# A change to a kernel

A Trainium2 kernel in raw Bass. Each change is traced through the code before it is run; then its result is given, and at the end why.

## The inputs

From the reference program:

~~~python
kernel_name = 'mk_adaln_d1_jaxref_r8_7fcaa9'
~~~

The reference program's inputs, by name, type and shape:

~~~text
L0_attn_x: float32 [8, 256, 256]
L0_attn_W_qkv: float32 [8192, 256]
L0_attn_W_z: float32 [4096, 256]
L0_attn_W_b: float32 [32, 256]
L0_attn_W_a: float32 [32, 256]
L0_attn_conv_w: float32 [8192, 4]
L0_attn_dt_bias: float32 [32]
L0_attn_A_log: float32 [32]
L0_attn_norm_w: float32 [128]
L0_attn_W_out: float32 [256, 4096]
L0_ffn_w_gate: float32 [256, 1024]
L0_ffn_w_up: float32 [256, 1024]
L0_ffn_w_down: float32 [1024, 256]
L0_c: float32 [8, 256]
L0_wmod: float32 [256, 1536]
~~~

## The kernel

This version passes the check below. Parts that the changes do not touch are left out, as marked.

~~~python
from collections import namedtuple
from contextlib import ExitStack
import concourse.bass as bass
from concourse import mybir
ALU = mybir.AluOpType
ACT = mybir.ActivationFunctionType
AXX = mybir.AxisListType.X
F32 = mybir.dt.float32
F16 = mybir.dt.float16
P = 128
HP = P // 2
B, T, C = 8, 256, 256
# ... lines 13 to 16 left out
CK = C // P
BG = 2
NB = B // BG
CH = T // P
TL = BG * CH
TOK = BG * T
U = TL * PV
NT = B * CH
STEPS = NK * NB
LOOP = 2 * NB
LEVELS = (2, 4, 8, 16, 32, 64)
NL = len(LEVELS)
# ... lines 29 to 38 left out
W_SCALE = 64.0
Y_SCALE = P ** 0.5 / (2.0 * W_SCALE * W_SCALE)
# ... lines 41 to 44 left out
def adaln_deltanet_ffn(nc, x, wh, nw, wba, dtb, alog, wgate, wup, wdown, cT, wmod, out):
    with ExitStack() as ctx:
        def sb(name, shape, dt=F32):
            return ctx.enter_context(nc.sbuf_tensor(name, shape, dt))
        S = {}
        def sig(name):
            if name not in S:
                S[name] = ctx.enter_context(nc.semaphore(name))
            return S[name]
        def need(eng, name, count):
            if count <= 0:
                return
            eng.wait_ge(sig(name), count)
        bank = [ctx.enter_context(nc.psum_tensor(f"bank{i}", [P, 512], F32)) for i in range(8)]
# ... lines 59 to 72 left out
        y_acc = sb("y_acc", [P, NT, C])
# ... lines 74 to 81 left out
        kn = sb("kn", [P, 2, TL, P])
# ... lines 83 to 90 left out
        at, e_raw = ae[:, 0], ae[:, 1]
        lt, gt = at[:, 0], at[:, 1]
        e_b = sb("e_b", [P, U, P + 1])
        b_le = sb("b_le", [P, U, P])
        pt = sb("pt", [P, 2, U, P])
# ... lines 96 to 114 left out
        def flat(ap):
            return ap.rearrange("p u s -> p (u s)")
# ... lines 117 to 123 left out
        setup_pt = pt[:].rearrange("p r u s -> p (r u s)")
        wmod_late = flat(e_raw)
        def wmod_cols(kk, i):
            if kk == 0:
                return setup_pt[:, i * C:i * C + C]
            return setup_pt[:, (6 + i) * C:(7 + i) * C] if i < 2 else wmod_late[:, (i - 2) * C:(i - 1) * C]
        small = b_le[:].rearrange("p u s -> p (u s)")
        wba_sb = small[:, 0:CK * 2 * NV].rearrange("p (k h) -> p k h", k=CK)
# ... lines 132 to 134 left out
        cT_sb = small[:, 256:256 + CK * B].rearrange("p (k b) -> p k b", k=CK)
        c_th = small[:, 272:272 + CK * B].rearrange("p (k b) -> p k b", k=CK)
        silu_c = f_small[:, 0:CK * B].rearrange("p (k b) -> p k b", k=CK)
# ... lines 138 to 141 left out
        gate_raw, g_abs = (flat(tt[0:B])[:, i * 2 * C:i * 2 * C + 2 * C].rearrange("p (h c) -> p h c", h=2) for i in range(2))
        gate_rows, g_sign = (flat(go[0:B])[:, i * 2 * C:i * 2 * C + 2 * C].rearrange("p (h c) -> p h c", h=2) for i in range(2))
# ... lines 144 to 146 left out
        log_coarse, log_fine = (sol[:, i].rearrange("p (b h t v) -> p b t h v", b=NB, t=TL, v=PV) for i in (1, 2))
        rank_parts = inv[:].rearrange("p r u s -> p (r u s)").rearrange("p (b k s) -> p b k s", b=NB, k=RANK)
        rank_store = nc.dram_tensor("rank_store", (P, NB, RANK, P), F16, kind="Internal").ap()
        def rank_rows(r, side):
            return (moving, standing)[side][HP:HP + 2 * RANK, r].rearrange("p u s -> p (u s)")
        gate_store = nc.dram_tensor("gate_store", (B, 2 * C), F32, kind="Internal").ap()
        wg_raw = w_raw[:, 0:WCOLS]
        cc_flat = cc[:].rearrange("p i t -> p (i t)")
        wu_raw = cc_flat
        wd_sb = ae[:].rearrange("p i u s -> p (i u s)").rearrange("p (f c) -> p f c", c=C)
        wg_parts = [w16[:, 0, a].rearrange("p (k n) -> p k n", k=CK) for a in range(2)]
        wu_flat = [moving[:].rearrange("p r u s -> p (r u s)"), yl[:, 0:2].rearrange("p l u s -> p (l u s)")]
# ... lines 159 to 165 stand in the diff
        f_gate = flat(b_le[:])
        f_h = [flat(e_b[:])[:, 0:1024], kn[:].rearrange("p r t s -> p (r t s)")]
        f_s = [o[:].rearrange("p t v d -> p (t v d)"), flat(osq[:]), flat(zth[:]), flat(zg[:])]
        f_adj, f_part, f_keep = (yl[:, i].rearrange("p u s -> p (u s)").rearrange("p (i n) -> p i n", i=PLANES)
                                 for i in (2, 3, 4))
        f_two = flat(yl[:, 5])[:, 0:512].rearrange("p (i n) -> p i n", i=2)
        yo = [sol[:, 4][:, 0:C], sol[:, 4][:, C:2 * C]]
# ... lines 173 to 176 left out
        x_t = x.rearrange("(n t p) c -> n p t c", p=P, t=TL)
# ... lines 178 to 180 left out
        def head(s):
            return s.hp * 2 + s.i // NB
        def blk(s):
            return s.i % NB
        def par(s):
            return (s.i // NB) % 2
# ... lines 187 to 193 left out
        def over_tiles(ap):
            return ap.unsqueeze(1).unsqueeze(1).broadcast_to([P, TL, PV, P])
# ... lines 196 to 225 left out
        def _(sp):
            sp.dma_start(cT_sb, cT).then_inc(sig("x_dma_0"), 16)
            sp.dma_start(x_in[0], x_t[0]).then_inc(sig("x_dma_0"), 16)
            sp.dma_start(setup_pt[:, 0:2 * C], wmod[:, 0, 0:2 * C]).then_inc(sig("cond_dma"), 16)
            sp.dma_start(setup_pt[:, 6 * C:8 * C], wmod[:, 1, 0:2 * C]).then_inc(sig("cond_dma"), 16)
            sp.dma_start(x_in[1], x_t[1]).then_inc(sig("x_dma_1"), 16)
            sp.dma_start(w_raw[:, 0:ZCOL], wh[0][:, 0:ZCOL]).then_inc(sig("w_dma"), 16)
            for b in range(2, NB):
                sp.dma_start(x_in[b], x_t[b]).then_inc(sig(f"x_dma_{b}"), 16)
# ... lines 235 to 239 left out
            sp.dma_start(setup_pt[:, 2 * C:6 * C], wmod[:, 0, 2 * C:]).then_inc(sig("setup_dma"), 16)
            sp.dma_start(wmod_late, wmod[:, 1, 2 * C:]).then_inc(sig("setup_dma"), 16)
# ... lines 242 to 250 left out
            def load_rank(n):
                need(sp, "e_ps", (n - 1) * 2)
                hp_, b_ = n // NB, n % NB
# ... lines 254 to 260 left out
            sp.dma_start(gate_store, gate_rows.rearrange("p h c -> p (h c)")).then_inc(sig("gate_dma"), 16)
            for n in range(2, STEPS):
                load_rank(n)
                if n % NB == 0 and n // NB + 1 < NK:
                    load_weights(n // NB + 1, n // NB + 1)
            sp.wait_ge(sig("w_lo"), NK * 4)
            sp.wait_ge(sig("wc"), NK)
# ... lines 268 to 277 stand in the diff
            sp.wait_ge(sig("ql"), STEPS)
# ... lines 279 to 285 stand in the diff
            sp.wait_ge(sig("ah"), STEPS)
            sp.wait_ge(sig("eb"), STEPS)
# ... lines 288 to 302 stand in the diff
                sp.wait_ge(sig(f"out_dma_{i}"), NT // 2 * 16)
        @block.gpsimd
        def _(pool):
# ... lines 306 to 343 left out
            def layernorm_rstd(b):
                ts = slice(b * TL, b * TL + TL)
                pool.wait_ge(sig("ln_aggr"), (b + 1) * TL)
                gp.tensor_tensor(ve[:, ts], mv[:, ts, 1], eps[:, 0:TL], ALU.add).then_inc(sig("ln_eps"), 1)
# ... lines 348 to 356 left out
            gp.memset(e_b[:], 0.0).then_inc(cst, 1)
# ... lines 358 to 389 left out
            def scaled_low(s):
                n = N(s)
                need(pool, "ush", n + 1)
                gp.tensor_tensor(us16[:, 1], us, us16[:, 0], ALU.subtract).then_inc(sig("usl"), 1)
# ... lines 394 to 407 left out
            def decay_beta(s):
# ... lines 409 to 413 left out
                gp.tensor_tensor(e_b[:, :, 1:P + 1], e_raw, b_le[:], ALU.mult).then_inc(sig("eb"), 1)
            def gate_output(s):
                n = N(s)
                need(pool, "zg", n * 2 + 2)
                need(pool, "oo", n + 1)
                need(pool, "o0", n + 1)
                need(pool, "oss", n + 1)
                gp.tensor_tensor(flat(osq[:]), o[:].rearrange("p t v d -> p (t v d)"), flat(zg[:]),
                                 ALU.mult).then_inc(sig("zo"), 1)
            def low_half(s):
# ... lines 424 to 426 left out
                gp.tensor_tensor(a_lo[:, ring(s)], at, a_hi[:], ALU.subtract).then_inc(sig("al"), 1)
            def output_scale(s):
                n = N(s)
                need(pool, "oss", n + 1)
                need(pool, "osc", n * 2)
                need(pool, "n2m", n + 1)
                gp.tensor_tensor(osc[:, 0], oss[:], n2m[:, blk(s), 1].unsqueeze(2).broadcast_to([P, TL, PV]),
                                 ALU.add).then_inc(sig("osc"), 1)
                need(pool, "osc", n * 2 + 1)
                need(pool, "go", n)
                gp.tensor_tensor(osc[:, 1].rearrange("p t v -> p (t v)"), osc[:, 0].rearrange("p t v -> p (t v)"),
                                 mhalf[:, 0:U], ALU.pow).then_inc(sig("osc"), 1)
            def scaled_output(s):
                n = N(s)
                need(pool, "osc", n * 2 + 2)
                need(pool, "zo", n + 1)
                need(pool, "gt_ps", n * 2)
                if n == 0:
                    pool.wait_ge(sig("gate_dma"), 32)
                gp.tensor_tensor(go[:], osq[:],
                                 osc[:, 1].rearrange("p t v -> p (t v)").unsqueeze(2).broadcast_to([P, U, P]),
                                 ALU.mult).then_inc(sig("go"), 1)
            def unit_system(s):
                n = N(s)
                need(pool, "at", n + 1)
                need(pool, "h_ps", (n - 1) * 2)
                gp.affine_select(out=a1[:, ring(s)], in_=at, compare_op=ALU.not_equal, fill=1.0, base=0,
                                 pattern=[[0, U], [1, P]], channel_multiplier=-1).then_inc(sig("a1"), 1)
            def first_inverse(s):
                n = N(s)
                need(pool, "a1", n + 1)
                need(pool, "tm_ps", (n - 1) * 2)
                gp.tensor_tensor(invT[:, ring(s)], maskT1[:].unsqueeze(1).broadcast_to([P, U, P]), a1[:, ring(s)],
                                 ALU.mult).then_inc(sig("it"), 1)
# ... lines 461 to 467 stand in the diff
                r_ = slice(j % 8, j % 8 + 1)
                gp.tensor_tensor(f_ve[:, r_], f_mv[:, j % 8, 1:2], eps[:, 0:1], ALU.add).then_inc(sig("ln_eps"), 1)
                pool.wait_ge(sig("ln_eps"), NB + j + 1)
                gp.tensor_tensor(f_rstd[:, r_], f_ve[:, r_], mhalf[:, 0:1], ALU.pow).then_inc(sig("ln_rstd"), 1)
            def hidden_low(j):
                b, ts = j // TL, slice(j % TL * P, j % TL * P + P)
                pool.wait_ge(sig("f_hi"), j + 1)
                gp.tensor_tensor(h16[:, 1, :, b, ts], h_f[:, j % 4], h16[:, 0, :, b, ts], ALU.subtract).then_inc(sig("f_lo"), 1)
            def add_residual(j):
                pool.wait_ge(sig("yo_mul"), j + 1)
                gp.tensor_tensor(yo[j % 2], yo[j % 2], y_acc[:, j], ALU.add).then_inc(sig("yo_ready"), 1)
            def body(s0, s1, s2, s3):
                if s3:
                    gate_output(s3)
# ... lines 482 to 487 stand in the diff
                    low_half(s1)
                if s2:
                    scaled_low(s2)
                if s0:
                    queries_low(s0)
                if s3:
                    scaled_output(s3)
                if s0:
                    split_weights(s0)
                    if N(s0) > 0:
                        key_norm(s0)
                    masked_beta(s0)
# ... lines 500 to 522 stand in the diff
            all_steps(pool, body, last_bodies)
            for u in range(UNITS):
                if u >= 3:
                    add_residual(u - 3)
                if 0 < u < NT - 3:
                    hidden_low(u + 3)
                if u + 5 < NT:
                    add_input(u + 5)
# ... lines 531 to 534 left out
        def _(pe):
# ... lines 536 to 540 left out
            def modulation_columns(dst, kinds):
                for k in range(CK):
                    for i_, i in enumerate(kinds):
                        for kk in range(CK):
                            ins = m(dst[:, (k * 2 + i_) * B:(k * 2 + i_ + 1) * B], wmod_cols(kk, i)[:, k * P:k * P + P],
                                    silu_c[:, kk, :], start=(kk == 0), stop=(kk == CK - 1))
# ... lines 547 to 549 left out
            modulation_columns(bank[7][:, 288:320], (0, 1))
            def turn_input(b):
# ... lines 552 to 554 left out
                for k in range(CK):
                    need(pe, "hT", ((b - 2) * CK + k + 1) * BG)
                    for t in range(TL):
                        ins = tr(bank[b % 2 * 2 + k][:, t * P:t * P + P], xn[b % 2][:, t, k * P:k * P + P], ident[:])
                    ins.then_inc(sig("xnT_ps"), 1)
            def gate_products(b):
                pe.wait_ge(sig("hT"), (b + 1) * CK * BG)
# ... lines 562 to 570 left out
            m(bank[7][:, 256:256 + 2 * NV], ones[0:1, :], rows).then_inc(sig("rows_ps"), 1)
            pe.wait_ge(sig("rows_upper"), NL)
# ... lines 573 to 590 left out
            pe.wait_ge(sig("hT"), NB * CK * BG)
            def rank_sums():
                pe.wait_ge(sig("g_log"), 3 + 2 * NB)
# ... lines 594 to 599 left out
            def decay_sums():
# ... lines 601 to 605 left out
                m(bank[7][:], gt[:], gl).then_inc(sig("cum_ps"), 1)
# ... lines 607 to 612 left out
            def project(i, s):
# ... lines 614 to 617 left out
                split_product(bP[i % 2][:],
                              [[weights(s, a, c * QCOLS + i * P, c * QCOLS + i * P + P) for a in range(2)] for c in range(CK)],
                              [[h16[:, a, c, blk(s), :] for a in range(2)] for c in range(CK)]).then_inc(sig("proj_ps"), 1)
# ... lines 621 to 627 left out
            def z_rows(h, s):
# ... lines 629 to 634 left out
                ins.then_inc(sig("z_ps"), 1)
# ... lines 636 to 659 left out
            def turn_normed(s):
# ... lines 661 to 663 left out
                ins.then_inc(sig("knt_ps"), 1)
# ... lines 665 to 830 left out
            def body(s0, s1, s2, s3):
# ... lines 832 to 884 left out
                if s0:
                    need(pe, "vv", N(s0) * 2)
# ... lines 887 to 910 left out
                if s2:
                    second_output(s2)
                if s1:
# ... lines 914 to 919 stand in the diff
                    level_left(4, s1)
                    level_right(4, s1)
                if s3:
# ... lines 923 to 927 left out
                    key_query(s0)
                    key_key(s0)
                if s1:
# ... lines 931 to 945 stand in the diff
                for k in range(CK):
                    c_ = (j % 2) * C + k * P
                    ins = tr(bk[:, c_:c_ + P], xn_f[:, j % 8, k * P:k * P + P], ident[:])
                ins.then_inc(sig("f_xnT_ps"), 1)
            def expand(bk, parts, u):
                b, q, hh = u // TL, u // 2, u % 2
                ts = slice(q % BG * T, q % BG * T + T)
                for p_ in range(PLANES):
                    cols_ = slice(p_ * C + hh * P, p_ * C + hh * P + P)
                    ins = split_product(bk[p_ // 2][:, (p_ % 2) * T:(p_ % 2) * T + T],
                                        [[parts[a][:, k, cols_] for a in range(2)] for k in range(CK)],
                                        [[h16[:, a, k, b, ts] for a in range(2)] for k in range(CK)])
                    if p_ % 2:
                        yield ins
            def gate(u):
# ... lines 961 to 969 stand in the diff
                need(pe, "f_silu", (u - 1) * 2)
                for ins in expand(bank[2 + u % 2 * 2:4 + u % 2 * 2], wg_parts, u):
                    ins.then_inc(sig("gate_ps"), 1)
# ... lines 973 to 979 stand in the diff
            def down_part(j, hh, first, last):
                bk = bank[j % 2] if j >= NT - 4 else bank[0]
                u = j // 2 * 2 + hh
# ... lines 983 to 988 left out
                for p_ in range(PLANES):
                    ins = m(bk[:, (j % 2) * C:(j % 2) * C + C], s_[:, p_, j % 2 * P:j % 2 * P + P], wd_sb[:, 2 * p_ + hh, :],
# ... lines 991 to 996 left out
            def last_bodies(s0, s1, s2, s3):
                if not s2:
                    gate(1)
# ... lines 1000 to 1027 stand in the diff
                if 0 < u and u + 1 < UNITS:
                    gate(u + 1)
                    up(u + 1)
                if 0 < u < NT - 3:
                    turn_hidden(u + 3)
# ... lines 1033 to 1038 left out
        def _(act):
# ... lines 1040 to 1056 left out
            for b in range(NB):
                for k in range(CK):
                    act.wait_ge(sig("xnT_ps"), b * CK + k + 1)
                    for g in range(BG):
                        s_ = b * BG + g
                        A(hT[:, b, k, g * T:g * T + T], bank[b % 2 * 2 + k][:, g * T:g * T + T], ACT.Identity,
                          scale=modT[:, k * 6 + 1, s_:s_ + 1], bias=modT[:, k * 6, s_:s_ + 1]).then_inc(sig("hT"), 1)
                act.wait_ge(sig("hT"), (b + 1) * CK * BG)
# ... lines 1065 to 1072 left out
            A(expA, bank[7][:, 256 + NV:256 + 2 * NV], ACT.Exp).then_inc(sig("rows_ready"), 1)
            A(dtb_b, bank[7][:, 256:256 + NV], ACT.Copy).then_inc(sig("rows_ready"), 1)
# ... lines 1075 to 1079 left out
            def rank_high():
                for i in range(2):
                    act.wait_ge(sig("cum_ps"), i + 1)
                    A(rank_parts[:, :, 2 * i], bank[4 + i][:].rearrange("p (b s) -> p b s", s=P), ACT.Copy).then_inc(sig("logs_read"), 1)
            def level_start():
                act.wait_ge(sig("same_ps"), 1)
                for u in range(U):
                    A(yl[:, :, u], ident16[:].unsqueeze(1).broadcast_to([P, NL, P]), ACT.Copy).then_inc(sig("yl_ready"), 1)
            def gates_kept():
                act.wait_ge(sig("mod_ps"), 1)
                A(gate_raw, bank[4][0:B, :].rearrange("p (h c) -> p h c", h=2), ACT.Copy).then_inc(sig("mod_copied"), 1)
# ... lines 1091 to 1129 left out
            def keys_normed(s):
# ... lines 1131 to 1134 left out
                for t in range(TL):
                    A(kn[:, ring(s), t], bB[0][:, t * P:t * P + P], ACT.Copy, scale=rn[:, t:t + 1]).then_inc(sig("kn"), 1)
# ... lines 1137 to 1147 left out
            def cross_kept(s):
# ... lines 1149 to 1152 left out
                A(kx16[:, ring(s), 0].rearrange("p g i s -> p (g i) s"), grid(bB[1]), ACT.Copy,
                  scale=1.0 / KQ_SCALE).then_inc(sig("kx"), 1)
            def values_turned(p_, s):
# ... lines 1156 to 1159 left out
                A(v[:, ring(s), :, p_], grid(bB[p_]), ACT.Copy).then_inc(sig("vv"), 1)
# ... lines 1161 to 1165 left out
            def high_half(s):
# ... lines 1167 to 1169 left out
                A(a_hi[:], at, ACT.Copy).then_inc(sig("ah"), 1)
            def inverse_odds(s):
# ... lines 1172 to 1175 left out
                A(odds(inv[:, ring(s)]), ident16[:].rearrange("p (b h) -> p b h", h=2)[:, :, 1].unsqueeze(1)
                  .broadcast_to([P, U, HP]), ACT.Copy).then_inc(sig("io"), 1)
            def inverse_left(l, s):
                need(act, "left_ps", N(s) * NL + l + 1)
                A(lefts(inv[:, ring(s)], l), halves(bL[0], l), ACT.Copy).then_inc(sig("x_ready"), 1)
            def inverse_right(l, s):
                need(act, "right_ps", N(s) * NL + l + 1)
                need(act, "left_ps", N(s) * NL + l + 1)
                A(rights(invT[:, ring(s)], l), halves(bL[1], l), ACT.Copy).then_inc(sig("xt_ready"), 1)
            def level_rows_last(s):
# ... lines 1186 to 1189 left out
                A(yl[HP:P, YL, :, 0:HP], bL[0][HP:P, :].rearrange("p (u s) -> p u s", s=HP), ACT.Copy,
                  scale=-1.0).then_inc(sig("yt"), 1)
# ... lines 1192 to 1220 left out
            def first_output(s):
# ... lines 1222 to 1224 left out
                A(o[:].rearrange("p (g c) v d -> p g c (v d)", c=CH)[:, :, 0, :],
                  bS[0][:].rearrange("p (g n) -> p g n", g=BG), ACT.Copy).then_inc(sig("o0"), 1)
# ... lines 1227 to 1247 left out
            def z_tanh(h, s):
                n = N(s)
                need(act, "z_ps", n * 2 + h + 1)
# ... lines 1251 to 1258 left out
            def gate_weights_high():
                act.wait_ge(sig("w_dma"), (NK + 1) * 16)
                need(act, "y_ps", (STEPS - NB) * 2)
                need(act, "z_ps", (STEPS - NB) * 2)
# ... lines 1263 to 1265 left out
            def up_weights_high(lo, hi):
                act.wait_ge(sig("wu_dma"), 16)
                need(act, "e_ps", STEPS * 2)
                for q in range(lo, hi):
                    qs_ = slice(q * 512, q * 512 + 512)
                    A(wu_flat[0][:, qs_], wu_raw[:, qs_], ACT.Copy, scale=W_SCALE).then_inc(sig("w_hi"), 1)
            def hidden_turned(j):
                b, g, ts = j // TL, j // CH, slice(j % TL * P, j % TL * P + P)
                act.wait_ge(sig("f_xnT_ps"), j + 1 if j >= TL else (j // 2 + 1) * 2)
                need(act, "f_lo", j - 3)
# ... lines 1276 to 1283 stand in the diff
                      bias=modT[:, k * 6 + 3, g:g + 1]).then_inc(sig("f_hT"), 1)
                act.wait_ge(sig("f_hT"), (j + 1) * CK)
                A(h16[:, 0, :, b, ts], h_f[:, j % 4], ACT.Copy).then_inc(sig("f_hi"), 1)
            def gate_silu(u):
                if u == 0:
                    act.wait_ge(sig("f_w_lo"), 8)
                    act.wait_ge(sig("eb"), STEPS)
                need(act, "f_h", u * 2)
                for hf in range(2):
                    act.wait_ge(sig("gate_ps"), u * 2 + hf + 1)
                    A(f_gate[:, hf * 512:hf * 512 + 512], bank[2 + u % 2 * 2 + hf][:], ACT.Silu,
                      scale=1.0 / W_SCALE).then_inc(sig("f_silu"), 1)
# ... lines 1296 to 1299 left out
            def body(s0, s1, s2, s3):
# ... lines 1301 to 1364 left out
                        level_start()
                    keys_normed(s0)
                if s2:
# ... lines 1368 to 1373 stand in the diff
                    inverse_left(4, s1)
                    inverse_right(4, s1)
                    level_rows_last(s1)
# ... lines 1377 to 1380 left out
                    z_tanh(1, s1)
                if s0:
                    high_half(s0)
# ... lines 1384 to 1409 stand in the diff
            for u in range(UNITS):
                if u + 1 < UNITS:
                    gate_silu(u + 1)
                if 0 < u < NT - 3:
                    hidden_turned(u + 3)
# ... lines 1415 to 1417 left out
        def _(dve):
            V = nc.vector
            def silu_condition():
                dve.wait_ge(sig("silu_c"), 1)
                V.tensor_scalar(c_th, c_th, 1.0, 0.5, ALU.add, ALU.mult).then_inc(sig("silu_c"), 1)
# ... lines 1423 to 1431 left out
            def layernorm(b):
                dve.wait_ge(sig("ln_rstd"), b + 1)
                need(dve, "xnT_ps", (b - 1) * CK)
# ... lines 1435 to 1438 left out
            def modulation(part, src):
                modT_k = modT[:].rearrange("p (k m) b -> p k m b", m=6)
                dve.wait_ge(sig("modT_ps"), part + 1)
                V.tensor_copy(modT_k[:, :, 3 * part:3 * part + 2],
                              src.rearrange("p (k i b) -> p k i b", k=CK, i=2)).then_inc(sig("modT_copied"), 1)
                dve.wait_ge(sig("modT_copied"), part + 1)
                plus = modT_k[:, :, 3 * part + 1]
                V.tensor_scalar(plus, plus, 1.0, None, ALU.add).then_inc(sig("modT_ready"), 1)
            def level_masks():
                dve.wait_ge(sig("same_ps"), 1)
                dve.wait_ge(sig("same_ends"), 2)
                V.tensor_copy(same[:, 1:5].rearrange("p l s -> p (l s)"), bank[6][:]).then_inc(sig("same_ready"), 1)
                V.tensor_copy(same[:, 5:7].rearrange("p l s -> p (l s)"), bank[7][:, 0:2 * P]).then_inc(sig("same_ready"), 1)
                dve.wait_ge(sig("same_ready"), 2)
                V.tensor_tensor(mask[:], same[:, 0:7], same[:, 1:8], ALU.subtract).then_inc(sig("mask_steps"), 1)
            def level_masks_diagonal():
                dve.wait_ge(sig("mask_steps"), 3)
                V.tensor_tensor(mask[:], mask[:], ident16[:].unsqueeze(1).broadcast_to([P, 7, P]), ALU.add).then_inc(sig("mask_done"), 1)
# ... lines 1457 to 1460 left out
            def guard_gates():
# ... lines 1462 to 1465 left out
                V.tensor_scalar(g_sign, g_sign, -1.0, None, ALU.add).then_inc(sig("gate_rows"), 1)
# ... lines 1467 to 1470 left out
            def decay_columns():
                dve.wait_ge(sig("ba_ps"), NB)
                for i in range(2):
                    V.tensor_copy(ba[:, 8 * i:8 * i + 8], bank[4 + i][:].rearrange("p (t h) -> p t h", h=2 * NV)).then_inc(sig("ba_done"), 1)
# ... lines 1475 to 1477 left out
                V.tensor_tensor(av, av, dtb_b.unsqueeze(1).broadcast_to([P, NT, NV]), ALU.add).then_inc(sig("ba_done"), 1)
# ... lines 1479 to 1481 left out
            def decay_logs():
                dve.wait_ge(sig("ba_exp"), 2)
                V.tensor_scalar(ba_one, ba_one, 1.0, None, ALU.add).then_inc(sig("ba_done"), 1)
                dve.wait_ge(sig("ba_done"), 5)
                dve.wait_ge(sig("ba_exp"), 3)
                V.tensor_tensor(ba_dt, ba_dt, ba_neg, ALU.add).then_inc(sig("ba_done"), 1)
# ... lines 1488 to 1493 left out
                V.tensor_scalar(log_part, glog, LOG_GRID, None, ALU.add).then_inc(sig("g_log"), 1)
                dve.wait_ge(sig("g_log"), 3)
                five = lambda ap: ap.rearrange("p (b t) (h v) -> p b t h v", t=TL, v=PV)
                for b in range(NB):
                    V.tensor_scalar(log_coarse[:, b], five(log_part)[:, b], -LOG_GRID, None,
                                    ALU.add).then_inc(sig("g_log"), 1)
                dve.wait_ge(sig("g_log"), 3 + NB)
# ... lines 1501 to 1531 left out
            def convolve(i, j, s):
# ... lines 1533 to 1539 left out
                V.scalar_tensor_tensor(dst, src, wc[:, par(s), i, 3 - j:4 - j], dst, ALU.mult,
                                       ALU.add).then_inc(sig(f"conv{i}"), 1)
            def squared_norms(i, s):
                n = N(s)
                need(dve, f"sq{i}", n + 1)
                V.tensor_reduce(n2[:, blk(s), i], sq[:, i], AXX, ALU.add).then_inc(sig("n2"), 1)
# ... lines 1546 to 1557 left out
            def cross_low(s):
                need(dve, "kx", N(s) + 1)
                V.scalar_tensor_tensor(kx16[:, ring(s), 1].rearrange("p g i s -> p (g i) s"), grid(bB[1]), 1.0 / KQ_SCALE,
                                       kx16[:, ring(s), 0].rearrange("p g i s -> p (g i) s"), ALU.mult,
                                       ALU.subtract).then_inc(sig("kxl"), 1)
            def decayed_keys(s):
# ... lines 1564 to 1568 left out
                V.tensor_tensor(at.rearrange("p (t v) s -> p t v s", v=PV),
                                e_b[:, :, 0:P].rearrange("p (t v) s -> p t v s", v=PV),
                                grid(bB[0]).unsqueeze(2).broadcast_to([P, TL, PV, P]), ALU.mult).then_inc(sig("at"), 1)
            def decayed_queries(s):
# ... lines 1573 to 1576 left out
                V.tensor_tensor(pt[:, ring(s)].rearrange("p (t v) s -> p t v s", v=PV),
                                e_b[:, :, 1:P + 1].rearrange("p (t v) s -> p t v s", v=PV),
                                grid(bB[1]).unsqueeze(2).broadcast_to([P, TL, PV, P]), ALU.mult).then_inc(sig("pt"), 1)
            def first_inverse(s):
# ... lines 1581 to 1583 left out
                V.tensor_tensor(evens(inv[:, ring(s)]), bB[0][:].rearrange("p (u b) -> p u b", u=U),
                                mask[:, 0].rearrange("p (b h) -> p b h", h=2)[:, :, 0].unsqueeze(1).broadcast_to([P, U, HP]),
                                ALU.mult).then_inc(sig("iv"), 1)
# ... lines 1587 to 1604 left out
            def second_rest(s):
                n = N(s)
                need(dve, "ks_ps", n + 1)
                if n == 0:
                    dve.wait_ge(sig("cols_ready"), COLS_READY)
                need(dve, "u1_ps", n)
                for g in range(BG):
                    for p_ in range(PV):
                        c_, t = (g * PV + p_) * P, 2 * g + 1
                        V.scalar_tensor_tensor(rr[:, c_:c_ + P], bS[1][:, c_:c_ + P],
                                               col(NEGP, s, t, p_), v[:, ring(s), t, p_],
                                               ALU.mult, ALU.add).then_inc(sig("rr"), 1)
            def second_output(s):
# ... lines 1618 to 1622 left out
                V.tensor_tensor(o[:].rearrange("p (g c) v d -> p g c (v d)", c=CH)[:, :, 1, :],
                                bS[0][:].rearrange("p (g n) -> p g n", g=BG), qs.rearrange("p (g n) -> p g n", g=BG),
                                ALU.add).then_inc(sig("oo"), 1)
            def output_sums(s):
                n = N(s)
                need(dve, "osq", n + 1)
                need(dve, "osc", (n - 1) * 2 + 1)
                V.tensor_reduce(oss[:].rearrange("p t v -> p (t v)"), osq[:], AXX, ALU.add).then_inc(sig("oss"), 1)
            def z_gate(h, s):
# ... lines 1632 to 1634 left out
                V.scalar_tensor_tensor(zg[:, 2 * h:2 * h + 2].rearrange("p t d -> p (t d)"),
                                       zth[:, 2 * h:2 * h + 2].rearrange("p t d -> p (t d)"), 1.0, bP[h][:],
                                       ALU.add, ALU.mult).then_inc(sig("zg"), 1)
            def output_low(h, s):
                n = N(s)
                need(dve, "gh", n * 2 + h + 1)
                V.scalar_tensor_tensor(goT16[:, 1, 4 * h:4 * h + 4], grid(bP[h]), nw_sb[:, 0:1],
                                       goT16[:, 0, 4 * h:4 * h + 4], ALU.mult, ALU.subtract).then_inc(sig("gw"), 1)
            def add_output(h, s):
                n = N(s)
                need(dve, "y_ps", n * 2 + h + 1)
                dst = y_acc[:, blk(s) * TL + 2 * h:blk(s) * TL + 2 * h + 2].rearrange("p t c -> p (t c)")
                if head(s) == 0:
                    V.tensor_copy(dst, bP[h][:]).then_inc(sig("ya"), 1)
                else:
                    need(dve, "ya", (n - NB) * 2 + h + 1)
                    V.tensor_tensor(dst, dst, bP[h][:], ALU.add).then_inc(sig("ya"), 1)
            def gate_weights_low(q):
                dve.wait_ge(sig("w_hi"), NK * 8 + q + 1)
                qs_ = slice(q * 512, q * 512 + 512)
                V.scalar_tensor_tensor(w16[:, 0, 1, qs_], wg_raw[:, qs_], W_SCALE, w16[:, 0, 0, qs_], ALU.mult,
                                       ALU.subtract).then_inc(sig("f_w_lo"), 1)
            def up_weights_low(q):
                dve.wait_ge(sig("w_hi"), NK * 8 + 4 + q + 1)
                need(dve, "left_ps", STEPS * NL)
                need(dve, "right_ps", STEPS * NL)
                qs_ = slice(q * 512, q * 512 + 512)
                V.scalar_tensor_tensor(wu_flat[1][:, qs_], wu_raw[:, qs_], W_SCALE, wu_flat[0][:, qs_], ALU.mult,
# ... lines 1663 to 1670 stand in the diff
                need(dve, "ln_rstd", NB + j - 7 if j > 7 else 0)
                V.bn_stats(f_stats[:, j % 8], y_acc[:, j]).then_inc(sig("ln_stats"), 1)
                dve.wait_ge(sig("ln_stats"), NT + j + 1)
                V.bn_aggr(f_mv[:, j % 8], f_stats[:, j % 8]).then_inc(sig("ln_aggr"), 1)
            def hidden_normed(j):
                dve.wait_ge(sig("ln_rstd"), NB + j + 1)
                if j == 0:
                    dve.wait_ge(sig("f_w_lo"), 4)
                need(dve, "f_xnT_ps", j - 7)
                V.tensor_scalar(xn_f[:, j % 8], y_acc[:, j], f_mv[:, j % 8, 0:1], f_rstd[:, j % 8:j % 8 + 1],
                                ALU.subtract, ALU.mult).then_inc(sig("xn"), 1)
            def hidden_product(u):
                need(dve, "f_abs", u - 1)
                need(dve, "f_s", u - 1)
                if u == 1:
                    dve.wait_ge(sig("knt_ps"), STEPS)
                for hf in range(2):
                    hs = slice(hf * 512, hf * 512 + 512)
                    dve.wait_ge(sig("f_silu"), u * 2 + hf + 1)
                    dve.wait_ge(sig("up_ps"), u * 2 + hf + 1)
                    V.tensor_tensor(f_h[u % 2][:, hs], f_gate[:, hs], bank[6 + hf][:], ALU.mult).then_inc(sig("f_h"), 1)
# ... lines 1692 to 1698 left out
            def count(u):
                dve.wait_ge(sig("f_adj"), u * 3 + 3)
                V.scalar_tensor_tensor(f_part[:, 0:2], f_adj[:, 1:3], -1.0, f_two, ALU.add,
                                       ALU.add).then_inc(sig("f_part"), 1)
# ... lines 1703 to 1717 left out
            def gate_down(j):
# ... lines 1719 to 1721 left out
                bk = bank[j % 2] if j >= NT - 4 else bank[0]
                V.tensor_tensor(yo[j % 2], bk[:, (j % 2) * C:(j % 2) * C + C], gates_f[:, j // CH],
                                ALU.mult).then_inc(sig("yo_mul"), 1)
            def body(s0, s1, s2, s3):
# ... lines 1726 to 1733 left out
                if s0:
# ... lines 1735 to 1738 left out
                    convolve(1, 1, s0)
                    convolve(1, 2, s0)
                    convolve(1, 3, s0)
                    if N(s0) == 0:
# ... lines 1743 to 1748 stand in the diff
                    convolve(2, 3, s0)
                    convolve(3, 1, s0)
                if s1:
# ... lines 1752 to 1757 stand in the diff
                if s3:
                    output_low(0, s3)
                if s0:
                    convolve(3, 3, s0)
                    if N(s0) == 0:
                        step_columns()
# ... lines 1764 to 1771 stand in the diff
                if s3:
                    output_low(1, s3)
# ... lines 1774 to 1786 stand in the diff
                        modulation(1, bank[5][:, 0:32])
                        guard_gates()
                        dve.wait_ge(sig("mask_done"), 2)
# ... lines 1790 to 1793 left out
                    decayed_queries(s0)
                    decayed_keys(s0)
                if s1:
# ... lines 1797 to 1823 stand in the diff
                    second_output(s2)
                    output_sums(s2)
# ... lines 1826 to 1831 stand in the diff
                    gate_down(u - 3)
                if u + 5 < NT:
                    gated(u + 5)
# ... lines 1835 to 1837 left out
                if u + 4 < NT:
                    hidden_normed(u + 4)
                if u + 1 < UNITS:
                    hidden_product(u + 1)
                count(u)
                if u + 5 < NT:
                    hidden_stats(u + 5)
# ... lines 1845 to 1847 left out
_OUT = (B, T, C)
def kernel(**inputs):
# ... lines 1850 to 1860 left out
    for h in range(NK):
        vs = slice(h * PV * P, (h + 1) * PV * P)
        q, k, vv = wq[h * P:(h + 1) * P], wq[qd + h * P:qd + (h + 1) * P], wq[2 * qd:][vs]
        cv = cw[2 * qd:][vs]
        taps = [cw[qd + h * P:qd + (h + 1) * P], cw[h * P:(h + 1) * P], cv[:P], cv[P:]]
        heads.append(np.concatenate([rows128(np.concatenate([k, q, vv], 0).T).reshape(P, -1),
# ... lines 1867 to 1889 left out
~~~

## The check

Each version is built for the chip and then run in the instruction-level simulator with its race detector on. The run must end, and the outputs must be finite and agree with the reference within bounds. A version can fail by a data race, a semaphore race, a deadlock, NaN or inf, wrong values, a read of memory that it has not written, or a refusal by the build. The simulator fills memory that was never written with NaN and refuses most reads of bytes that still belong to an earlier tile.

## Change 1, to the kernel above

~~~diff
--- before.py
+++ after.py
@@ -159,7 +159,9 @@
         wu_parts = [w_.rearrange("p (k n) -> p k n", k=CK) for w_ in wu_flat]
         gates_a = pt[:].rearrange("p r u s -> p (r u s)").rearrange("p (g c) -> p g c", c=C)
         gates_f = sol[:, 0:4].rearrange("p i n -> p (i n)").rearrange("p (g c) -> p g c", c=C)
-        x_f = [v[:, i].rearrange("p t v d -> p (t v d)").rearrange("p (t c) -> p t c", c=C) for i in range(2)]
+        x_v = [v[:, i].rearrange("p t v d -> p (t v d)").rearrange("p (t c) -> p t c", c=C) for i in range(2)]
+        x_f = [flat(e_b[:])[:, 0:1024].rearrange("p (t c) -> p t c", c=C), x_v[0], x_v[1], x_v[0]]
+        gates_0 = kn[:].rearrange("p r t s -> p (r t s)")[:, 0:BG * C].rearrange("p (g c) -> p g c", c=C)
         xn_f = w_raw[:, 0:WCOLS].rearrange("p (t c) -> p t c", c=C)
         h_f = sq[:].rearrange("p r t s -> p (r t s)").rearrange("p (t k s) -> p t k s", k=CK, s=P)
         f_rank_in = cc_flat[:, 0:1024]
@@ -268,10 +270,15 @@
             sp.dma_start(wg_raw, wgate.rearrange("p k n -> p (k n)")).then_inc(sig("w_dma"), 16)
             sp.wait_ge(sig("gate_dma"), 32)
             def load_inputs(b):
-                sp.dma_start(x_f[b % 2], x_t[b]).then_inc(sig(f"f_x_{b % 2}"), 16)
+                sp.dma_start(x_f[b], x_t[b]).then_inc(sig(f"f_x_{b % 2}"), 16)
             def load_gates(dst, kind, half):
                 rows_ = gate_store[4 * half:4 * half + 4, kind * C:kind * C + C]
                 return sp.dma_start(dst[:, 4 * half:4 * half + 4], rows_.unsqueeze(0).broadcast_to([P, 4, C]))
+            sp.wait_ge(sig("knt_ps"), STEPS)
+            sp.dma_start(gates_0, gate_store[0:BG, 0:C].unsqueeze(0).broadcast_to([P, BG, C])).then_inc(sig("f_g0"), 16)
+            sp.wait_ge(sig("at"), STEPS)
+            sp.wait_ge(sig("pt"), STEPS)
+            load_inputs(0)
             sp.wait_ge(sig("vt_ps"), STEPS * 2)
             sp.wait_ge(sig("kq_ps"), STEPS)
             sp.wait_ge(sig("qh"), STEPS)
@@ -279,7 +286,7 @@
             sp.dma_start(wu_raw, wup.rearrange("p k n -> p (k n)")).then_inc(sig("wu_dma"), 16)
             sp.wait_ge(sig("rr"), (STEPS - 1) * 4)
             sp.wait_ge(sig("u0_ps"), STEPS - 1)
-            load_inputs(0)
+            load_inputs(1)
             sp.wait_ge(sig("o1_ps"), STEPS - 1)
             load_gates(gates_a, 0, 0).then_inc(sig("f_ga"), 16)
             sp.wait_ge(sig("al"), STEPS)
@@ -288,15 +295,15 @@
             sp.dma_start(wd_sb, wdown).then_inc(sig("wd_dma"), 16)
             sp.wait_ge(sig("rr"), STEPS * 4)
             sp.wait_ge(sig("u0_ps"), STEPS)
-            load_inputs(1)
+            load_inputs(2)
             sp.wait_ge(sig("o1_ps"), STEPS)
             load_gates(gates_a, 0, 1).then_inc(sig("f_ga"), 16)
             for half in range(2):
                 load_gates(gates_f, 1, half).then_inc(sig("f_gf"), 16)
             for j in range(NT):
-                if j % TL == 0 and j // TL + 2 < NB:
-                    need(sp, "x2_ready", j + TL)
-                    load_inputs(j // TL + 2)
+                if j == 0:
+                    sp.wait_ge(sig("x2_ready"), 2 * TL)
+                    load_inputs(3)
                 sp.wait_ge(sig("yo_ready"), j + 1)
                 sp.dma_start(out_t[j], yo[j % 2]).then_inc(sig(f"out_dma_{j % 2}"), 16)
             for i in range(2):
@@ -461,7 +468,7 @@
             def add_input(j):
                 pool.wait_ge(sig("x2_mul"), j + 1)
                 pool.wait_ge(sig(f"f_x_{j // TL % 2}"), (j // TL // 2 + 1) * 16)
-                gp.tensor_tensor(y_acc[:, j], y_acc[:, j], x_f[j // TL % 2][:, j % TL], ALU.add).then_inc(sig("x2_ready"), 1)
+                gp.tensor_tensor(y_acc[:, j], y_acc[:, j], x_f[j // TL][:, j % TL], ALU.add).then_inc(sig("x2_ready"), 1)
             def hidden_rstd(j):
                 pool.wait_ge(sig("ln_aggr"), NT + j + 1)
                 need(pool, "xn", NT + j - 7 if j > 7 else 0)
@@ -482,6 +489,9 @@
                 if s1:
                     unit_system(s1)
                     first_inverse(s1)
+                    if not s0:
+                        for j in range(TL):
+                            add_input(j)
                 if s3:
                     output_scale(s3)
                 if s1:
@@ -500,23 +510,20 @@
                     if N(s0) == 0:
                         key_norm(s0)
                     decay_beta(s0)
-            def last_bodies(s0, s1, s2, s3):
-                gate_output(s3)
-                if s2:
-                    for j in range(TL):
-                        add_input(j)
-                if not s2:
-                    hidden_low(2)
-                    hidden_low(3)
-                output_scale(s3)
-                if s2:
-                    scaled_low(s2)
-                scaled_output(s3)
-                if s2:
+                if s1 and not s0:
                     for j in range(TL):
                         hidden_rstd(j)
                     hidden_low(0)
                     hidden_low(1)
+            def last_bodies(s0, s1, s2, s3):
+                gate_output(s3)
+                if s2:
+                    scaled_low(s2)
+                output_scale(s3)
+                scaled_output(s3)
+                if s2:
+                    hidden_low(2)
+                    hidden_low(3)
                 if not s2:
                     add_input(TL)
                     hidden_rstd(TL)
@@ -914,6 +921,9 @@
                     level_rows(4, s1)
                     bank_z(0, s0, s3)
                     z_rows(0, s1)
+                    if not s0:
+                        turn_hidden(0)
+                        turn_hidden(1)
                 if s0:
                     turn_normed(s0)
                 if s1:
@@ -931,15 +941,21 @@
                     level_left(5, s1)
                     bank_z(1, s0, s3)
                     z_rows(1, s1)
+                    if not s0:
+                        turn_hidden(2)
+                        turn_hidden(3)
                     residue(s1)
                     level_right(5, s1)
             def turn_hidden(j):
                 pe.wait_ge(sig("xn"), NT + j + 1)
-                bk = bank[7 - j // 2] if j < TL else bank[1]
+                bk = bank[2 + j // 2] if j < TL else bank[1]
                 if j < TL:
-                    pe.wait_ge(sig("x_ready"), STEPS * NL)
-                    pe.wait_ge(sig("xt_ready"), STEPS * NL)
-                    pe.wait_ge(sig("yt"), STEPS)
+                    pe.wait_ge(sig("iv"), STEPS)
+                    pe.wait_ge(sig("pt"), STEPS)
+                    pe.wait_ge(sig("at"), STEPS)
+                    pe.wait_ge(sig("vv"), STEPS * 2)
+                    pe.wait_ge(sig("kx"), STEPS)
+                    pe.wait_ge(sig("kxl"), STEPS)
                 else:
                     pe.wait_ge(sig("ya"), STEPS * 2)
                     need(pe, "f_hT", j * CK)
@@ -961,9 +977,7 @@
                 pe.wait_ge(sig("f_lo"), (u // 2 + 1) * 2)
                 pe.wait_ge(sig("f_w_lo"), 4)
                 if u == 0:
-                    pe.wait_ge(sig("iv"), STEPS)
-                    pe.wait_ge(sig("pt"), STEPS)
-                    pe.wait_ge(sig("vv"), STEPS * 2)
+                    pe.wait_ge(sig("f_hT"), TL * CK)
                 elif u == 1:
                     pe.wait_ge(sig("oo"), STEPS)
                     pe.wait_ge(sig("u1"), STEPS)
@@ -973,7 +987,9 @@
             def up(u):
                 if u == 0:
                     pe.wait_ge(sig("f_w_lo"), 8)
-                    pe.wait_ge(sig("f_hT"), TL * CK)
+                    pe.wait_ge(sig("x_ready"), STEPS * NL)
+                    pe.wait_ge(sig("xt_ready"), STEPS * NL)
+                    pe.wait_ge(sig("yt"), STEPS)
                 need(pe, "f_h", u * 2)
                 for ins in expand(bank[6:8], wu_parts, u):
                     ins.then_inc(sig("up_ps"), 1)
@@ -1000,28 +1016,23 @@
                 if s2:
                     refine(s2)
                     first_values(s2)
+                    gate(0)
                     key_state(s2)
                     first_output(s2)
-                    turn_hidden(0)
-                    turn_hidden(1)
                 bank_turn_output(0, s0, s3)
                 turn_output(0, s3)
                 if s2:
                     query_state(s2)
                     second_values(s2)
-                    turn_hidden(2)
-                    turn_hidden(3)
+                    up(0)
                 bank_turn_output(1, s0, s3)
                 turn_output(1, s3)
                 bank_output(0, s0)
                 project_output(0, s3)
                 if s2:
                     second_output(s2)
-                    gate(0)
                 bank_output(1, s0)
                 project_output(1, s3)
-                if s2:
-                    up(0)
             all_steps(pe, body, last_bodies)
             up(1)
             for u in range(UNITS):
@@ -1276,8 +1287,9 @@
                 if j == 0:
                     act.wait_ge(sig("modT_ready"), 2)
                     act.wait_ge(sig("n2"), STEPS * 2)
-                    act.wait_ge(sig("z_ps"), STEPS * 2)
-                bk = bank[7 - j // 2] if j < TL else bank[1]
+                if j % TL == 0:
+                    act.wait_ge(sig("z_ps"), (STEPS - NB + b + 1) * 2)
+                bk = bank[2 + j // 2] if j < TL else bank[1]
                 for k in range(CK):
                     c_ = (j % 2) * C + k * P
                     A(h_f[:, j % 4, k], bk[:, c_:c_ + P], ACT.Identity, scale=modT[:, k * 6 + 4, g:g + 1],
@@ -1368,6 +1380,9 @@
                     output_squares(s2)
                 if s1:
                     z_tanh(0, s1)
+                    if not s0:
+                        hidden_turned(0)
+                        hidden_turned(1)
                 if s0:
                     keys_turned(s0)
                 if s1:
@@ -1384,26 +1399,24 @@
                 if s1:
                     inverse_right(5, s1)
             def last_bodies(s0, s1, s2, s3):
-                if not s2:
-                    gate_silu(0)
-                if s2:
-                    up_weights_high(0, 2)
+                if s2:
+                    hidden_turned(2)
                     refined(s2)
-                    up_weights_high(2, 4)
+                    hidden_turned(3)
                     first_scaled(s2)
                     scaled_high(s2)
                     first_kept(s2)
+                    up_weights_high(0, 2)
                     first_output(s2)
-                    hidden_turned(0)
-                    hidden_turned(1)
+                    up_weights_high(2, 4)
                 output_high(0, s3)
+                if s2:
+                    gate_silu(0)
                 if s2:
                     query_part(s2)
                 output_high(1, s3)
                 if s2:
                     second_kept(s2)
-                    hidden_turned(2)
-                    hidden_turned(3)
                     output_squares(s2)
             all_steps(act, body, last_bodies)
             magnitude(0)
@@ -1663,8 +1676,12 @@
                                        ALU.subtract).then_inc(sig("f_w_lo"), 1)
             def gated(j):
                 dve.wait_ge(sig("ya"), (STEPS - NB + j // TL + 1) * 2)
-                dve.wait_ge(sig("f_ga"), (j // 8 + 1) * 16)
-                V.scalar_tensor_tensor(y_acc[:, j], y_acc[:, j], Y_SCALE, gates_a[:, j // CH], ALU.mult,
+                if j < TL:
+                    dve.wait_ge(sig("f_g0"), 16)
+                else:
+                    dve.wait_ge(sig("f_ga"), (j // 8 + 1) * 16)
+                gates_j = gates_0[:, j // CH] if j < TL else gates_a[:, j // CH]
+                V.scalar_tensor_tensor(y_acc[:, j], y_acc[:, j], Y_SCALE, gates_j, ALU.mult,
                                        ALU.mult).then_inc(sig("x2_mul"), 1)
             def hidden_stats(j):
                 dve.wait_ge(sig("x2_ready"), j + 1)
@@ -1743,6 +1760,11 @@
                         rank_low()
                 if s1:
                     level_rows(1, s1)
+                    if not s0:
+                        for j in range(TL):
+                            gated(j)
+                        gate_weights_low(0)
+                        gate_weights_low(1)
                 if s0:
                     convolve(2, 1, s0)
                     convolve(2, 2, s0)
@@ -1752,6 +1774,9 @@
                     level_rows(2, s1)
                 if s2:
                     second_rest(s2)
+                    if not s0:
+                        gate_weights_low(2)
+                        gate_weights_low(3)
                 if s0:
                     convolve(3, 2, s0)
                     squared_norms(0, s0)
@@ -1764,8 +1789,8 @@
                 if s1:
                     level_rows(3, s1)
                     if not s0:
-                        gate_weights_low(0)
-                        gate_weights_low(1)
+                        hidden_stats(0)
+                        hidden_stats(1)
                 if s0:
                     squared_norms(1, s0)
                     guarded_norms(s0)
@@ -1774,13 +1799,18 @@
                     add_output(0, s3)
                 if s2:
                     second_output(s2)
+                    if not s0:
+                        hidden_normed(0)
+                        hidden_normed(1)
+                        hidden_stats(2)
+                        hidden_stats(3)
                 if s1:
                     level_rows(4, s1)
+                if s2:
+                    output_sums(s2)
                     if not s0:
-                        gate_weights_low(2)
-                        gate_weights_low(3)
-                if s2:
-                    output_sums(s2)
+                        hidden_normed(2)
+                        hidden_normed(3)
                 if s0:
                     if N(s0) == 0:
                         level_masks_diagonal()
@@ -1797,27 +1827,19 @@
                     z_gate(0, s1)
                     correction(s1)
                     z_gate(1, s1)
-                    if not s0:
-                        for j in range(TL):
-                            gated(j)
                 if s0:
                     first_inverse(s0)
             def last_bodies(s0, s1, s2, s3):
                 if s2:
-                    for j in range(TL):
-                        hidden_stats(j)
-                    for j in range(TL):
-                        hidden_normed(j)
                     up_weights_low(0)
                     up_weights_low(1)
+                    second_rest(s2)
                 if not s2:
                     hidden_stats(TL)
-                    hidden_product(0)
-                if s2:
-                    second_rest(s2)
+                output_low(0, s3)
+                if s2:
                     up_weights_low(2)
                     up_weights_low(3)
-                output_low(0, s3)
                 output_low(1, s3)
                 add_output(0, s3)
                 if s2:
@@ -1826,6 +1848,7 @@
                 add_output(1, s3)
                 if s2:
                     gated(TL)
+                    hidden_product(0)
             all_steps(dve, body, last_bodies)
             for u in range(UNITS):
                 if u >= 3:
~~~

### Trace

1. Hunks in order.
- Views: `x_f` becomes e_b[0:1024], v ring 0, v ring 1, v ring 0. `gates_0` is the first 512 columns of kn.
- SP: loads gates_0 (`f_g0`) and block 0 early, and shifts blocks 1 and 2 into the old slots. Block 3 waits for `x2_ready` 8. The `gates_a` halves keep their places.
- Pool: `add_input(0..3)`, `hidden_rstd` and `hidden_low(0,1)` move into the drain body (s1 set, s0 empty).
- PE: `turn_hidden(0..3)` moves into that body on banks 2 and 3; `gate(0)` and `up(0)` move earlier.
- ACT: `hidden_turned`, `up_weights_high` and `gate_silu(0)` are reordered, and the `z_ps` wait is per block.
- DVE: `gated(0..3)` waits `f_g0` instead of `f_ga`; stats, norms and weight halves move.

2. Sizes: B=8, T=256, so NB=4, TL=4, NT=16, CH=2. kn ring 0 holds TL*P=512 columns, and gates_0 needs BG*C=512. A block needs 4*256=1024 columns. e_b holds U*129 columns per partition, at least 1024 with U=8. All fit.

3. Is kn free for gates_0? SP waits `knt_ps` >= STEPS, the last printed transpose out of kn. The later writer `hidden_product(1)` into f_h[1] is on DVE behind the `gated(0..3)` readers. Its `f_silu` waits descend from `x2_ready`, which came after `x2_mul`. Closed on printed lines.

4. Is e_b free for block 0? SP waits `at` and `pt` >= STEPS, the two readers of e_b. Those readers follow the last `eb` write. `hidden_product(0)` later overwrites it, after DVE waited for `x2_ready` in `hidden_stats(0..3)`. Closed.

5. Can the x loads mix their counts? Blocks 0 and 2 share `f_x_0`; `add_input(0)` waits 16. Block 2 is issued after `rr` >= STEPS*4. The last four rr increments come from `second_rest` in DVE's last bodies, behind `hidden_stats(0)`, which waits `x2_ready` 1. Pool gave that only after `f_x_0` reached 16. So load 0 has completed before load 2 starts. Blocks 1 and 3 share `f_x_1`, and load 3 waits `x2_ready` 8, which follows the reads of block 1. Both are ordered.

6. Can SP hang at j=0 on `x2_ready` 8? Pool makes add_input(4) in the last bodies and 5, 6, 7 at u=0, 1, 2, before `add_residual(0)`. DVE makes gated(5..7) at the same u. None needs an output DMA or block 3. `add_input(12)` comes at u=7. No cycle.

7. Does the same ordering survive for `f_ga`? SP issues `load_gates(gates_a, 0, 0).then_inc(sig("f_ga"), 16)` after `o1_ps` STEPS-1. It then waits `al`, `ah`, `eb`, issues wd_sb, waits `rr` STEPS*4 and `u0_ps` STEPS, issues block 2, waits `o1_ps` STEPS, and issues `load_gates(gates_a, 0, 1)` on the same semaphore. SP itself never waits on `f_ga`.

8. Before the change, DVE ran `gated(0..3)` in the drain body, each waiting `f_ga` >= 16. That preceded `second_rest` in the last bodies, whose increments bring `rr` to STEPS*4. So the second half could not be issued until the first had fully landed.

9. Now j<TL takes the `f_g0` branch. The first `f_ga` wait is in `gated(4)`: (4//8+1)*16 = 16. It stands near the end of the first last body, after `second_rest(s2)` and the second-output work. `rr` STEPS*4 therefore no longer implies `f_ga` >= 16. `u0_ps` and `o1_ps` come from PE products that do not wait for half 0 of gates_a; `al`, `ah` and `eb` concern the decay matrices.

10. Could another wait supply the edge? `f_g0` and `f_x_0` completions are other DMAs, and nothing before the second half waits for block 2 or wd_sb to land. The Trainium skill's DMA page states that completion is not FIFO per issuing engine, and that two in-flight DMAs sharing one semaphore can satisfy a threshold by mixed partial increments. Queue order on SP is thus no closure. `f_ga` >= 16 in gated(4..7) can be met by, say, 12 from half 0 and 4 from half 1, while gates_a rows 2 and 3 are still partly unwritten. Even when half 0 is fast in time, no edge orders the second increment against the wait.

11. Remaining semaphores: `f_g0` has one DMA. `f_gf` has two, and its wait is not printed. `wu_dma` is single here.

12. Does PE's drain body hang? `turn_hidden(0)` waits `xn` NT+1 from DVE's `hidden_normed(0)`, after `second_output(s2)`, whose PE product is issued before. `ln_rstd` comes from Pool after `scaled_low(s2)` and `scaled_output(s3)`, work of earlier stages. `turn_hidden(2)` waits DVE past `output_sums(s2)`, fed by `output_squares(s2)`, ahead of `hidden_turned(0)` on ACT. No printed cycle. The place of `gate_weights_high` on ACT is left out.

13. Last bodies: `up(0)` waits `f_w_lo` 8. DVE reaches `up_weights_low(2,3)` after `output_low(0)`, which needs `output_high(0)`, which needs `turn_output(0)`, ahead of `up(0)` on PE. `gate_silu(0)` needs `gate(0)`, already issued, and the same eight halves. It closes without a circle.

14. h16 block 0 is overwritten under `z_ps` (STEPS-3)*2, which covers step STEPS-4, the last user of block 0. Banks 2 and 3 are guarded by `iv`, `pt`, `at`, `vv`, `kx` and `kxl`. `gate(0)` waits `f_hT` 8 before reusing them.

15. Weighing: data placement and progress hold on the printed lines. The lost edge is `f_ga`: two DMAs of 16 on one semaphore, with a wait for 16 that either can feed. The missing order exists on every schedule, so the forecast is a semaphore race at `gated(4)`, met before any wrong value would be noticed.

Verdict before the run: it fails with a semaphore race (chance of passing: 10 in 100).

### Result

The version failed with a semaphore race.

~~~text
SemaphoreRace: DVE (I-49247) waits for semaphore $130 f_ga >= 16, which can be met by SP (I-326) (incremented it to 16) and also by SP (I-335) (incremented it to 32): on hardware the wait may pass after either.
~~~

## Trying a fix

Steps 7 to 10 found it: DVE I-49247 is the `f_ga` wait for 16 in `gated`; SP I-326 and I-335, reaching 16 and 32, are the two `gates_a` loads. SP can order the second after the first's increments; one wait there keeps the moved work.

~~~diff
--- before.py
+++ after.py
@@ -298,4 +298,5 @@
             load_inputs(2)
             sp.wait_ge(sig("o1_ps"), STEPS)
+            sp.wait_ge(sig("f_ga"), 16)
             load_gates(gates_a, 0, 1).then_inc(sig("f_ga"), 16)
             for half in range(2):
~~~

Only the first half can now bring `f_ga` to 16, and the second load is issued after that, so its increments cannot feed the wait in `gated(4)` to `gated(7)`. The new wait depends on a DMA already issued, so it adds no cycle; no space or semaphore is added. The `f_x_0` and `f_x_1` pairs are ordered by steps 5 and 6. The remaining risk is a second fault in the reordered drain work, part of which rests on left-out lines. Chance of passing: 82 in 100.

The patched version passed the check.

The pass confirms that one SP wait orders the two increments of `f_ga` in the simulator; the patched version was not run on a chip. It cures the fault and restores the order that the passing kernel had. It gives up having both `gates_a` halves in flight together, which a second semaphore for the later half would allow. The moved blocks passed together, and none was tested alone.

## Why change 1 failed

A wait for a count may ignore a later DMA's increment only when that increment is ordered after the wait, or after the increments that the wait counted. In the passing kernel the `f_ga` wait in `gated(0..3)` supplied that edge, through the last `rr` increments. Sending j < TL to `f_g0` removed it.

A chip is exposed too. The Trainium skill's DMA page says that two DMAs in flight on one semaphore can fill a count with mixed engine increments, so `gated(4)` could read gate rows that have not landed.

The trace in hindsight. The forecast was right, and by the true cause. Steps 8 and 9 decided it, and step 10 gave the mixed-count mechanism. Recounted: NT = 8*2 = 16, TL = 2*2 = 4, `gates_0` = 2*256 = 512 columns, the `f_ga` wait = 16, the `z_ps` wait for block 0 = (STEPS-3)*2; all stand. Step 2 took U=8 with the PV line left out, and steps 12 and 14 rest partly on bodies left out. The patched version keeps the other moves, so its pass settles the doubts about hangs and buffer reuse in steps 3 to 6 and 12 to 14 for the simulator only.

To carry over. When a change moves a consumer off a semaphore that two DMAs share, check whether its old wait was the only thing that kept the second DMA from being issued before the first count was seen. If so, another ordering edge for the remaining wait for the first count cures it, and so does giving the second DMA its own semaphore.
